# A change to a kernel

A Trainium2 kernel in raw Bass. Each change is traced through the code before it is run; then its result is given, and at the end why.

## The inputs

From the reference program:

~~~python
kernel_name = 'mk_seq_preln_d1_jaxref_r8_7d34bc'
_drawn_inputs = setup_inputs
def setup_inputs(seed: int=0):
    np.random.seed(seed)
    _w = jnp.asarray
    def _L0_attn_setup():
        import jax, jax.numpy as jnp
        import numpy as np
        key = jax.random.key(seed)
        k1, k2, k3 = jax.random.split(key, 3)
        N, S, D = (8, 256, 128)
        x = jax.random.normal(k1, (N, S, D), dtype=jnp.float32)
        std = np.sqrt(2.0 / D).astype(np.float32)
        w_lhs = jax.random.normal(k2, (1, 1, D), dtype=jnp.float32) * std
        w_rhs = jax.random.normal(k3, (1, 1, D), dtype=jnp.float32) * std
        return {'x': x, 'w_lhs': w_lhs, 'w_rhs': w_rhs}
    _L0_attn_in = _L0_attn_setup()
    def _L0_ffn_setup():
        import math
        import jax, jax.numpy as jnp
        import numpy as np
        TOP_K = 2
        _GELU_C = math.sqrt(2.0 / math.pi)
        def gelu_new(x):
            return 0.5 * x * (1.0 + jnp.tanh(_GELU_C * (x + 0.044715 * x * x * x)))
        key = jax.random.key(seed)
        ks = jax.random.split(key, 6)
        B, T, C, E, H = (2, 256, 128, 8, 512)
        s_in = 1.0 / math.sqrt(C)
        s_hid = 1.0 / math.sqrt(H)
        return {'x': jax.random.normal(ks[0], (B, T, C), dtype=jnp.float32), 'router_w': jax.random.normal(ks[1], (E, C), dtype=jnp.float32) * s_in, 'w_fc': jax.random.normal(ks[2], (E, C, H), dtype=jnp.float32) * s_in, 'b_fc': jax.random.normal(ks[3], (E, H), dtype=jnp.float32) * 0.02, 'w_proj': jax.random.normal(ks[4], (E, H, C), dtype=jnp.float32) * s_hid, 'b_proj': jax.random.normal(ks[5], (E, C), dtype=jnp.float32) * 0.02}
    _L0_ffn_in = _L0_ffn_setup()
    _d = {'L0_attn_x': _L0_attn_in['x'], 'L0_attn_w_lhs': _L0_attn_in['w_lhs'], 'L0_attn_w_rhs': _L0_attn_in['w_rhs'], 'L0_ffn_router_w': _L0_ffn_in['router_w'], 'L0_ffn_w_fc': _L0_ffn_in['w_fc'], 'L0_ffn_b_fc': _L0_ffn_in['b_fc'], 'L0_ffn_w_proj': _L0_ffn_in['w_proj'], 'L0_ffn_b_proj': _L0_ffn_in['b_proj']}
    _x0 = _d['L0_attn_x']
    _d['L0_attn_x'] = jax.random.normal(jax.random.fold_in(jax.random.key(seed), 1), (4, 1024, 128), dtype=_x0.dtype)
    del _x0
    return _d
def setup_inputs(seed=0):
    import zlib
    import numpy as np
    out = dict(_drawn_inputs(seed))
    spreads = {}
    factors = {'L0_ffn_b_fc': 6.116, 'L0_ffn_b_proj': 4.093}
    for name, (base, spread) in spreads.items():
        noise = np.random.default_rng([zlib.crc32(name.encode()), seed]).standard_normal(out[name].shape)
        drawn = base * np.exp(spread * noise) if base else spread * noise
        out[name] = jnp.asarray(drawn.astype(out[name].dtype))
    for name, factor in factors.items():
        out[name] = (out[name] * factor).astype(out[name].dtype)
    return out
~~~

## The kernel

This version passes the check below. Parts that the changes do not touch are left out, as marked.

~~~python
from contextlib import ExitStack
import concourse.bass as bass
from concourse import mybir
P = 128
F32 = mybir.dt.float32
F32R = mybir.dt.float32r
F16 = mybir.dt.float16
U32 = mybir.dt.uint32
I32 = mybir.dt.int32
ALU = mybir.AluOpType
ACT = mybir.ActivationFunctionType
AX_X = mybir.AxisListType.X
RMAX = bass.bass_isa.ReduceOp.max
EPS = 1e-5
TOP = 2.0 ** 14
def preln_attention_moe(nc, x, w_lhs, w_rhs, router_wT, w_fc, b_fc, w_proj, b_proj, out):
    NT = x.shape[1]
    D = x.shape[2]
    E = router_wT.shape[1]
    HID = w_fc.shape[2]
    HC = HID // P
    B = 4
    BT = NT // B
    S = BT * P
    N = NT * P
    K = 2
    ROW = D + 2
    H = 2
    W = H * P
    NB = 8
    NTILES = -(-((K * N + E * (W - 1)) // W) // NB) * NB
    EARLY = ((K * (N - S) - E * (W - 1)) // W) // NB * NB
    assert EARLY == 2 * NB
    NH = 4
    slots = nc.dram_tensor("slots", [E * N, ROW], F32, kind="Internal").ap()
    SPARE = K * N + E * W
    results = nc.dram_tensor("results", [SPARE + NTILES * W, D], F32, kind="Internal").ap()
    assert D == P and NT % (B * 8) == 0 and E == 8
    with ExitStack() as ctx:
        def sb(name, shape, dt):
            return ctx.enter_context(nc.sbuf_tensor(name, shape, dt))
        def sem(name):
            return ctx.enter_context(nc.semaphore(name))
        res = sb("res", [P, NT, D], F32)
        h_parts = sb("h_parts", [P, NT, 2 * D], F16)
        hT = sb("hT", [P, NT * P], F32)
# ... lines 47 to 57 left out
        row_sum = sb("row_sum", [P, NT], F32)
        inv_sum = sb("inv_sum", [P, 2], F32)
        att = sb("att", [P, 2, D], F32)
        w_d = sb("w_d", [P, 3], F32)
        ident = sb("ident", [P, P], F32)
        ident16 = sb("ident16", [P, P], F16)
        stats = sb("stats", [P, 2, BT, 6], F32)
        moments = sb("moments", [P, 2, BT, 2], F32)
        var_eps = sb("var_eps", [P, 2, BT], F32)
        rstd = sb("rstd", [P, 2, BT], F32)
        stats2 = sb("stats2", [P, 2, 6], F32)
        moments2 = sb("moments2", [P, 2, 2], F32)
        var2 = sb("var2", [P, 2, 1], F32)
        rstd2 = sb("rstd2", [P, 2, 1], F32)
        minus_half = sb("minus_half", [P, NT], F32)
        h2 = sb("h2", [P, 2, D], F32)
        h2_parts = hT[:, :].bitcast(F16).rearrange("p (t d) -> p t d", d=2 * D)
        h2T = sb("h2T", [P, 2, P], F32)
        raw_fc = sb("raw_fc", [P, E * HID], F32)
        raw_proj = sb("raw_proj", [P, E * HID], F32)
        wfc_hi = sb("wfc_hi", [P, E, HID], F16)
        wfc_lo = sb("wfc_lo", [P, E, HID], F16)
        wpr = sb("wpr", [P, E, HC, 2 * D], F16)
        bfc = sb("bfc", [P, E, HC], F32)
        bpr = sb("bpr", [P, E, D], F32)
        rwT = sb("rwT", [P, E], F32)
# ... lines 84 to 106 left out
        before = sb("before", [P, P], F16)
# ... lines 108 to 147 left out
        bank = [ctx.enter_context(nc.psum_tensor(f"bank{i}", [P, 512], F32)) for i in range(2)]
        sc_ps = ctx.enter_context(nc.psum_tensor("sc_ps", [P, 4, 512], F32))
        av_ps = ctx.enter_context(nc.psum_tensor("av_ps", [P, 2, 512], F32))
# ... lines 151 to 184 left out
        phi_made = sem("phi_made")
        plo_made = sem("plo_made")
        hi_turned = sem("hi_turned")
        lo_turned = sem("lo_turned")
        pThi_made = sem("pThi_made")
        pTlo_made = sem("pTlo_made")
        attended = sem("attended")
        inv_made = sem("inv_made")
        att_made = sem("att_made")
        res_made = sem("res_made")
        ln2_stats = sem("ln2_stats")
        ln2_moments = sem("ln2_moments")
        ln2_var = sem("ln2_var")
        ln2_rstd = sem("ln2_rstd")
        h2_made = sem("h2_made")
        h2hi_made = sem("h2hi_made")
        h2lo_made = sem("h2lo_made")
        h2_turned = sem("h2_turned")
        h2T_made = sem("h2T_made")
        routed = sem("routed")
        logits_out = sem("logits_out")
        gap_made = sem("gap_made")
        waited_apart = sem("waited_apart")
        peak_made = sem("peak_made")
        peaks_made = sem("peaks_made")
        dve_chain = sem("dve_chain")
        route_chain = sem("route_chain")
# ... lines 212 to 237 left out
        def par(u):
            return u % 2 if isinstance(u, int) else None
        N_CONSTS = 17
        block = ctx.enter_context(nc.Block())
        LAG = BT + 4
        assert NT - LAG == 2 * BT + 4
        def run_steps(eng, step):
            for u in range(LAG):
                step(u, u % 2, u % BT, u // BT)
            with eng.Fori(0, 2) as i:
                for j in range(BT):
                    at = (LAG + j) % BT
                    step(LAG + BT * i + j, j % 2, at, i + (LAG + j) // BT)
            for u in range(LAG + 2 * BT, NT):
                step(u, u % 2, u % BT, u // BT)
        PIECES = BT
        def piece(i):
            if i < PIECES:
                return (raw_fc[:, i * HID:(i + 1) * HID], wfc_hi[:, i, :], wfc_lo[:, i, :], 0)
            e = i - PIECES
            return (raw_proj[:, e * HID:(e + 1) * HID].rearrange("p (c d) -> p c d", c=HC), wpr[:, e, :, 0:D], wpr[:, e, :, D:2 * D], 1)
        def over(ap, n):
            return ap.unsqueeze(1).to_broadcast([P, n, E])
        def per(ap, n):
            return ap.unsqueeze(2).to_broadcast([P, n, E])
# ... lines 263 to 385 left out
        def pieces_at(u):
            return (u - 2,) if isinstance(u, int) and 2 <= u < 2 + PIECES else ()
        def peeled(eng, count, body):
            body(0)
            with eng.Fori(1, count) as i:
                body(i)
        def wait_apart(eng, sem, value):
            eng.wait_ge(sem, value)
            eng.sem_inc(waited_apart, 1)
        def later(i, least=1):
            return not isinstance(i, int) or i >= least
        def there(u):
            return not isinstance(u, int) or 0 <= u < NT
# ... lines 399 to 416 left out
        DIGIT = E.bit_length() - 1
        def no_experts(first):
            pass
        def expert_loader(engine, of):
            def load_digits(turn):
                return engine.value_load(turn_experts[0:1, bass.ds(turn, 1)], min_val=0, max_val=E ** NB - 1)
            def load_experts(first):
                if isinstance(first, int) and first == NTILES:
                    of.update({-2: of[NB - 2], -1: of[NB - 1]})
                    return
                turn = first // NB
                if isinstance(first, int) and first == 0:
                    digits = {0: load_digits(turn)}
                else:
                    digits = {-1: load_digits(turn - 1), 0: load_digits(turn)}
                for place in range(-2 if -1 in digits else 0, NB):
                    of[place] = (digits[place // NB] >> (DIGIT * (place % NB))) & (E - 1)
            return load_experts
        rank_ps = av_ps[:, 0, 3 * D + E:3 * D + E + (BT + 1) * E]
        def up_ps(a, c):
            return sc_ps[:, 2 * (a % 2) + c // 2, (c % 2) * W:(c % 2 + 1) * W]
        def tile_there(k):
            return not isinstance(k, int) or 0 <= k < NTILES
        @block.sync
        def _(sp):
            sp.dma_start(w_d[:, 0:1], w_lhs).then_inc(w_in, 16)
            sp.dma_start(w_d[:, 1:2], w_rhs).then_inc(w_in, 16)
            for b in range(B):
                sp.dma_start(res[:, b * BT:(b + 1) * BT, :], x[:, b * BT:(b + 1) * BT, :]).then_inc(x_in[b], 16)
            sp.dma_start(rwT[:, :], router_wT).then_inc(small_in, 16)
            sp.dma_start(bfc[:, :, :], b_fc).then_inc(small_in, 16)
# ... lines 448 to 453 left out
            def all_dispatched():
                for a in range(2):
                    sp.wait_ge(dispatched[a], 16 + 16 * K * (NT // 2))
                sp.wait_ge(table_made, 2)
            def load(k, a):
                start = sp.value_load(tile_start[0:1, bass.ds(k, 1)], min_val=0, max_val=E * N - W)
                if later(k, NB):
                    sp.wait_ge(returned[a], 16 * H * (k // NB))
                sp.dma_start(xs[a], slots[bass.ds(start, W), :].rearrange("(p h) r -> p h r", h=H)).then_inc(xs_in[a], 16)
# ... lines 463 to 469 left out
            for b in range(B):
                sp.wait_ge(added, b + 1)
                sp.dma_start(out[:, b * BT:(b + 1) * BT, :], res[:, b * BT:(b + 1) * BT, :]).then_inc(stored, 16)
            sp.wait_ge(stored, 16 * B)
        @block.gpsimd
        def _(pool):
            for m in (ident, ident16):
                pool.memset(m[:, :], 0.0).then_inc(consts, 1)
            pool.memset(minus_half[:, :], -0.5).then_inc(consts, 1)
            pool.iota(expert_id[:, :, :], pattern=[[0, BT], [1, E]], base=0, channel_multiplier=0,
                      allow_small_or_imprecise_dtypes=True).then_inc(consts, 1)
# ... lines 481 to 501 left out
            for m in (ident, ident16):
                pool.affine_select(out=m[:, :], in_=m[:, :], compare_op=ALU.not_equal, fill=1.0,
                                   base=0, pattern=[[-1, P]], channel_multiplier=1).then_inc(consts, 1)
            def scale(b):
                pool.wait_ge(var_made, b + 1)
                pool.tensor_tensor(rstd[:, b % 2, :], var_eps[:, b % 2, :], minus_half[:, 0:BT], ALU.pow).then_inc(rstd_made, 1)
            scale(0)
            for b in range(B):
                if b + 1 < B:
                    scale(b + 1)
                at = bass.ds(b * BT, BT)
                pool.wait_ge(h_made, (b + 1) * BT)
                pool.wait_ge(hhi_made, b + 1)
                pool.tensor_tensor(h_parts[:, at, D:2 * D], h_tile[:, b % 2, :, :], h_parts[:, at, 0:D], ALU.subtract).then_inc(hlo_made, 1)
            def scale_ln2(v, a):
                pool.wait_ge(ln2_var, v + 1)
                pool.tensor_tensor(rstd2[:, a, :], var2[:, a, :], minus_half[:, 0:1], ALU.pow).then_inc(ln2_rstd, 1)
            def step(u, a, j, b):
                if later(u, 2):
                    scale_ln2(u - 2, a)
                v = u + 1
                if there(v):
                    if later(v, 2):
                        pool.wait_ge(lo_turned, v - 1)
                    pool.wait_ge(phi_made, v + 1)
                    o = 1 - a
                    pool.tensor_tensor(prob_lo[:, o, :], prob[:, o, :], prob_hi[:, o, :], ALU.subtract).then_inc(plo_made, 1)
                if later(u, LAG):
                    dispatch(u - LAG, a)
                if isinstance(u, int) and u in (0, 1, 2):
                    low_part(u + 1)
                if isinstance(u, int) and u == 0:
                    pool.wait_ge(peak_made, 2)
                    pool.partition_all_reduce(peaks[:, 0:3], peak[:, 0:3], P, RMAX).then_inc(peaks_made, 1)
                for i in pieces_at(u - 1):
                    split_low_proj(i)
                if isinstance(u, int) and u == LAG - 4:
                    clear_empty()
                if isinstance(u, int) and u == LAG - 3:
                    number_empty()
                    store_empty(0)
                if isinstance(u, int) and u == LAG - 2:
                    store_empty(1)
                if isinstance(u, int) and u == LAG - 1:
                    for half in range(2):
                        pool.wait_ge(dispatched[half], 16)
            def low_part(b):
                cols = bass.ds(b * S, S)
                pool.wait_ge(hT_made, b + 1)
                pool.tensor_tensor(hT_lo[:, cols], hT[:, cols], hT_hi[:, cols].bitcast(F32), ALU.subtract).then_inc(hTlo_made, 1)
            def split_low_proj(i):
                raw, hi, lo, k = piece(PIECES + i)
                pool.wait_ge(wpr_scaled, i + 1)
                pool.wait_ge(wprhi_made, i + 1)
                pool.tensor_tensor(lo, raw, hi, ALU.subtract).then_inc(wpr_split, 1)
            EMPTY_PIECES = -(-E * H * ROW // HID)
            def clear_empty():
                pool.wait_ge(w_split, EMPTY_PIECES)
                pool.memset(empty, 0.0).then_inc(empty_made, 1)
            def number_empty():
                pool.wait_ge(empty_made, 1)
                pool.iota(empty[:, :, :, D], pattern=[[W, E], [1, H]], base=K * N, channel_multiplier=H,
                          allow_small_or_imprecise_dtypes=True).then_inc(empty_made, 1)
            def store_empty(half):
                pool.wait_ge(empty_made, 2)
                first = slots.rearrange("(e n) r -> e n r", e=E)[:, 0:W, :].rearrange("e (p h) r -> p e (h r)", h=H)
                of = slice(half * E // 2, (half + 1) * E // 2)
                pool.dma_start(first[:, of, :], empty[:, of, :, :].rearrange("p e h r -> p e (h r)")).then_inc(dispatched[half], 16)
            def dispatch(n, a):
                wait_apart(pool, stage_made, 3 * (n + 1))
                for k in range(K):
                    pool.indirect_dma_start(out=slots[:, :], out_offset=bass.IndirectOffsetOnAxis(ap=stage_slot[a][:, k:k + 1], axis=0),
                                            in_=stage[a][:, k, :], in_offset=None).then_inc(dispatched[a], 16)
            step(-1, 1, -1, 0)
            run_steps(pool, step)
# ... lines 577 to 582 left out
            def give_back(k, a):
                pool.wait_ge(row_made, k + 1)
                wait_apart(pool, gated_made, k + 1)
                for h in range(H):
                    pool.indirect_dma_start(out=results[:, :], out_offset=bass.IndirectOffsetOnAxis(ap=result_row[a][:, h:h + 1], axis=0),
                                            in_=gated[a][h], in_offset=None).then_inc(returned[a], 16)
            def step(k, a):
                if isinstance(k, int) and k < BT - 2:
                    dispatch(NT - BT + 2 + k, a % 2)
                if later(k, 3):
                    give_back(k - 3, (a - 3) % NB)
            run_tiles(pool, no_experts, step, 3, 0, lambda: None)
        @block.scalar
        def _(act):
# ... lines 597 to 606 left out
            def make_q(v, a):
                if later(v, 2):
                    act.wait_ge(scored, v - 1)
                    act.wait_ge(qlo_made, v - 1)
                cols = bass.ds(v * P, P)
                act.activation(q_hi[:, a, :], hT[:, cols], ACT.Copy, scale=w_d[:, 2:3]).then_inc(qhi_made, 1)
            def make_prob(v, a):
                act.wait_ge(max_made, v + 1)
                if isinstance(v, int) and v < 2:
                    act.wait_ge(hlo_made, B)
                    act.wait_ge(h_turned, B)
                if later(v, 2):
                    act.wait_ge(plo_made, v - 1)
                    act.wait_ge(hi_turned, v - 1)
                act.activation(prob[:, a, :], scores[a], ACT.Exp, bias=neg_max[:, a:a + 1],
                               accum_out=row_sum[:, bass.ds(v, 1)]).then_inc(prob_made, 1)
            def make_prob_hi(v, a):
                act.activation(prob_hi[:, a, :], scores[a], ACT.Exp, bias=neg_max[:, a:a + 1]).then_inc(phi_made, 1)
            def step(u, a, j, b):
                act.wait_ge(hi_turned, u + 1)
                if later(u, 2):
                    act.wait_ge(attended, u - 1)
                act.activation(probT_hi[:, a, :], turn_hi, ACT.Copy).then_inc(pThi_made, 1)
                if there(u + 2):
                    make_prob(u + 2, a)
                if later(u, 2):
                    copy_h2T(u - 2, a)
                if there(u + 2):
                    make_prob_hi(u + 2, a)
                if there(u + 4):
                    make_q(u + 4, a)
                for i in pieces_at(u):
                    split_high(i)
                    split_high_proj(i)
                if later(u, BT) and j == 3:
                    gate_exps(b - 1)
            def split_high(i):
                raw, hi, lo, k = piece(i)
                if i == 0:
                    act.wait_ge(scales_made, 1)
                act.activation(hi, raw, ACT.Copy, scale=scale_up[:, k:k + 1]).then_inc(whi_made, 1)
            def split_high_proj(i):
                raw, hi, lo, k = piece(PIECES + i)
                act.wait_ge(wpr_scaled, i + 1)
                act.activation(hi, raw, ACT.Copy).then_inc(wprhi_made, 1)
            def gate_exps(b):
                act.wait_ge(gap_made, b + 1)
                act.activation(gate2[:, :], gap[:, :], ACT.Exp).then_inc(gate_exp, 1)
            def copy_h2T(v, a):
                act.wait_ge(h2_turned, v + 1)
                if later(v, 2):
                    act.wait_ge(routed, v - 1)
                act.activation(h2_parts[:, v, 0:D], h2[:, a, :], ACT.Copy).then_inc(h2hi_made, 1)
                act.activation(h2T[:, a, :], av_ps[:, a, 2 * D:3 * D], ACT.Copy).then_inc(h2T_made, 1)
            make_q(0, 0)
            make_q(1, 1)
            make_prob(0, 0)
            make_prob_hi(0, 0)
            make_q(2, 0)
            make_prob(1, 1)
            make_prob_hi(1, 1)
            make_q(3, 1)
            run_steps(act, step)
            copy_h2T(NT - 2, 0)
            copy_h2T(NT - 1, 1)
            act.wait_ge(small_in, 48)
            expert = {}
            def copy_xT(k, a):
                act.wait_ge(xs_turned, k + 1)
                if later(k, NH):
                    act.wait_ge(fc_done, 2 * (k - NH + 1))
                act.activation(xT[:, a % NH, :], bank[a % 2][:, :].bitcast(F16)[:, 0:2 * W], ACT.Copy).then_inc(xT_made, 1)
            def gelu(k, a):
                e = expert[a]
                if later(k, NH):
                    act.wait_ge(hid_split, k - NH + 1)
                for c in range(HC):
                    if c % 2 == 0:
                        act.wait_ge(fc_done, k * 2 + c // 2 + 1)
                    act.activation(hid[:, a % NH, c, :], up_ps(a, c), ACT.Gelu_apprx_tanh,
                                   bias=bfc[:, e, c:c + 1], scale=scale_down[:, 0:1]).then_inc(gelu_done, 1)
            def gate(k, a):
                act.wait_ge(biased_made, k + 1)
                if later(k, NB):
                    act.wait_ge(returned[a], 16 * H * (k // NB))
                for h in range(H):
                    ins = act.activation(gated[a][h], biased[:, a % NH, h, :], ACT.Copy, scale=xs[a][:, h, D + 1:D + 2])
                ins.then_inc(gated_made, 1)
            def step(k, a):
                if tile_there(k + 1):
                    copy_xT(k + 1, (a + 1) % NB)
                if tile_there(k):
                    gelu(k, a)
                if later(k, 3):
                    gate(k - 3, (a - 3) % NB)
# ... lines 702 to 707 left out
        def _(pe):
# ... lines 709 to 730 left out
            def turn(u, a):
                for parts, to, made, copied, turned in ((prob_hi, turn_hi, phi_made, pThi_made, hi_turned),
                                                        (prob_lo, turn_lo, plo_made, pTlo_made, lo_turned)):
                    pe.wait_ge(made, u + 1)
                    if later(u):
                        pe.wait_ge(copied, u)
                    for t in range(BT):
                        mm = pe.transpose(to[:, t * P:(t + 1) * P], parts[:, a, t * P:(t + 1) * P], ident16[:, :])
                    mm.then_inc(turned, 1)
# ... lines 740 to 752 left out
            def step(u, a, j, b):
                if there(u + 2):
                    if j == BT - 2:
                        pe.wait_ge(hTlo_made, b + 2)
                    score(u + 2, a)
                if later(u, 3):
                    route(u - 3, 1 - a)
                if later(u, BT) and j == 4:
                    pe.wait_ge(att_made, u - 1)
                    rank_batch(b - 1)
                turn(u, a)
                if later(u):
                    attend(u - 1, 1 - a)
                if later(u, BT) and j == 4:
                    pe.wait_ge(ranks_kept, b)
                if later(u, 2):
                    turn_h2(u - 2, a)
            def rank_batch(b):
                pe.wait_ge(taken_made, b + 1)
                pe.matmul(rank_ps[:, :], before[:, :], taken[:, :, :].rearrange("p t e -> p (t e)"), start=True, stop=False,
                          skip_group_check=True)
                for t in range(BT):
                    later_tiles = rank_ps[:, (t + 1) * E:(BT + 1) * E].rearrange("p (t e) -> p t e", e=E)
                    mm = pe.matmul(later_tiles, ones16[:, :], taken[:, t:t + 1, :].to_broadcast([P, BT - t, E]), start=False,
                                   stop=(t == BT - 1), skip_group_check=True)
                mm.then_inc(ranked, 1)
            def turn_h2(v, a):
                pe.wait_ge(h2_made, v + 1)
                pe.transpose(av_ps[:, a, 2 * D:3 * D], h2[:, a, :], ident[:, :]).then_inc(h2_turned, 1)
            def route(v, a):
                pe.wait_ge(h2T_made, v + 1)
                pe.matmul(av_ps[:, a, 3 * D:3 * D + E], h2T[:, a, :], rwT[:, :], start=True, stop=True).then_inc(routed, 1)
# ... lines 785 to 797 left out
            def turn_slots(k, a):
                pe.wait_ge(xs_in[a], 16 * (k // NB + 1))
                if later(k, 2):
                    pe.wait_ge(xT_made, k - 1)
                o = bank[a % 2][:, :].bitcast(F16)
                for part in range(2):
                    for h in range(H):
                        x = xs[a][:, h, :].bitcast(F16)[:, part * D:(part + 1) * D]
                        mm = pe.transpose(o[:, part * W + h * P:part * W + (h + 1) * P], x, ident16[:, :])
                mm.then_inc(xs_turned, 1)
# ... lines 808 to 834 left out
            def step(k, a):
                if tile_there(k + 1):
                    turn_slots(k + 1, (a + 1) % NB)
                if tile_there(k):
                    up(k, a)
                if later(k, 2):
                    down(k - 2, (a - 2) % NB, expert[a - 2])
# ... lines 842 to 848 left out
        def _(dve):
            dve.wait_ge(w_in, 32)
            dve.tensor_tensor(w_d[:, 2:3], w_d[:, 0:1], w_d[:, 1:2], ALU.mult).then_inc(w_made, 1)
            def take_stats(b):
                dve.wait_ge(x_in[b], 16)
# ... lines 854 to 862 left out
                dve.wait_ge(moments_made, b + 1)
                dve.tensor_scalar(var_eps[:, b % 2, :], moments[:, b % 2, :, 1], EPS, None, ALU.add).then_inc(var_made, 1)
            def normalise(b):
                dve.wait_ge(rstd_made, b + 1)
                if b >= 2:
                    dve.wait_ge(h_turned, b - 1)
                    dve.wait_ge(hhi_made, b - 1)
                    dve.wait_ge(hlo_made, b - 1)
                for t in range(BT):
                    dve.tensor_scalar(h_tile[:, b % 2, t, :], res[:, b * BT + t, :], moments[:, b % 2, t, 0:1],
                                      rstd[:, b % 2, t:t + 1], ALU.subtract, ALU.mult).then_inc(h_made, 1)
            def low_part(b):
                cols = bass.ds(b * S, S)
                dve.wait_ge(hT_made, b + 1)
                dve.tensor_tensor(hT_lo[:, cols], hT[:, cols], hT_hi[:, cols].bitcast(F32), ALU.subtract).then_inc(hTlo_made, 1)
            take_stats(0)
            take_stats(1)
# ... lines 880 to 887 left out
            def link(ins):
                chain[0] += 1
                ins.then_inc(dve_chain, 1)
                dve.wait_ge(dve_chain, chain[0])
            def find_peaks(i):
                raw, _, _, k = piece(i)
                flat = (raw_fc, raw_proj)[k][:, (i % PIECES) * HID:(i % PIECES + 1) * HID]
                if i == 0:
                    dve.wait_ge(wfc_in, 16)
                if i == PIECES:
                    dve.wait_ge(wpr_in, 16)
                dve.tensor_reduce(piece_peak[:, k, i % PIECES:i % PIECES + 1], flat, AX_X, ALU.max,
                                  apply_absolute_value=True).then_inc(piece_peaks, 1)
            def join_peaks():
                dve.wait_ge(piece_peaks, 2 * PIECES)
                dve.tensor_reduce(peak[:, 0:2], piece_peak[:, :, :], AX_X, ALU.max).then_inc(peak_made, 1)
                dve.wait_ge(small_in, 48)
                dve.tensor_reduce(peak[:, 2:3], bfc[:, :, :].rearrange("p e c -> p (e c)"), AX_X, ALU.max,
                                  apply_absolute_value=True).then_inc(peak_made, 1)
            def find_scales():
                dve.wait_ge(peaks_made, 1)
                link(dve.scalar_tensor_tensor(out=peaks[:, 2:3], in0=peaks[:, 0:1], scalar=float(D) ** 0.5 * D * 1.01,
                                              in1=peaks[:, 2:3], op0=ALU.mult, op1=ALU.add))
                link(dve.tensor_scalar(peaks[:, 0:3], peaks[:, 0:3], 2.0 ** -90, 2.0 ** 100, ALU.max, ALU.min))
                link(dve.tensor_scalar(pow2[:, :].bitcast(U32), peaks[:, 0:3].bitcast(U32), 0x7F800000, None, ALU.bitwise_and))
                link(dve.reciprocal(scale_up[:, :], pow2[:, :]))
                link(dve.tensor_scalar(scale_up[:, :], scale_up[:, :], TOP, None, ALU.mult))
                dve.sem_inc(scales_made, 1)
                link(dve.tensor_scalar(scale_down[:, 0:3], pow2[:, :], 1.0 / TOP, None, ALU.mult))
                link(dve.tensor_tensor(scale_down[:, 3:4], scale_down[:, 1:2], scale_down[:, 2:3], ALU.mult))
            def scale_proj(i):
                raw, hi, lo, k = piece(PIECES + i)
                dve.tensor_scalar(raw, raw, scale_up[:, k:k + 1], None, ALU.mult).then_inc(wpr_scaled, 1)
            def split_low(i):
                raw, hi, lo, k = piece(i)
                dve.wait_ge(whi_made, i + 1)
                dve.scalar_tensor_tensor(out=lo, in0=raw, scalar=scale_up[:, k:k + 1], in1=hi,
                                         op0=ALU.mult, op1=ALU.subtract).then_inc(w_split, 1)
            def split_q(v, a):
                dve.wait_ge(qhi_made, v + 1)
                dve.scalar_tensor_tensor(out=q_lo[:, a, :], in0=hT[:, bass.ds(v * P, P)], scalar=w_d[:, 2:3],
                                         in1=q_hi[:, a, :].bitcast(F32), op0=ALU.mult, op1=ALU.subtract).then_inc(qlo_made, 1)
            def split_h2(v, a):
                dve.wait_ge(h2hi_made, v + 1)
                dve.tensor_tensor(h2_parts[:, v, D:2 * D], h2[:, a, :], h2_parts[:, v, 0:D], ALU.subtract).then_inc(h2lo_made, 1)
            def row_max(v, a):
                dve.wait_ge(scored, v + 1)
                if later(v, 2):
                    dve.wait_ge(phi_made, v - 1)
                dve.tensor_reduce(neg_max[:, a:a + 1], scores[a], AX_X, ALU.max, negate=True).then_inc(max_made, 1)
            def invert(v, a):
                dve.wait_ge(prob_made, v + 1)
                dve.reciprocal(inv_sum[:, a:a + 1], row_sum[:, bass.ds(v, 1)]).then_inc(inv_made, 1)
            def add_attention(v, a):
                dve.wait_ge(inv_made, v + 1)
                dve.wait_ge(attended, v + 1)
                dve.scalar_tensor_tensor(out=att[:, a, :], in0=av_ps[:, a, 0:D], scalar=inv_sum[:, a:a + 1],
                                         in1=res[:, v, :], op0=ALU.mult, op1=ALU.add).then_inc(res_made, 1)
            def add_attention_low(v, a):
                dve.wait_ge(res_made, v + 1)
                dve.scalar_tensor_tensor(out=res[:, v, :], in0=av_ps[:, a, D:2 * D], scalar=inv_sum[:, a:a + 1],
                                         in1=att[:, a, :], op0=ALU.mult, op1=ALU.add).then_inc(att_made, 1)
            def take_stats2(v, a):
                wait_apart(dve, att_made, v + 1)
                dve.bn_stats(stats2[:, a, :], res[:, v, :]).then_inc(ln2_stats, 1)
            def take_moments2(v, a):
                wait_apart(dve, ln2_stats, v + 1)
                dve.bn_aggr(moments2[:, a, :], stats2[:, a, :]).then_inc(ln2_moments, 1)
            def take_var2(v, a):
                dve.wait_ge(ln2_moments, v + 1)
                dve.tensor_scalar(var2[:, a, :], moments2[:, a, 1:2], EPS, None, ALU.add).then_inc(ln2_var, 1)
            def make_h2(v, a):
                dve.wait_ge(ln2_rstd, v + 1)
                if later(v, 2):
                    dve.wait_ge(h2lo_made, v - 1)
                    dve.wait_ge(h2_turned, v - 1)
                dve.tensor_scalar(h2[:, a, :], res[:, v, :], moments2[:, a, 0:1], rstd2[:, a, :],
                                  ALU.subtract, ALU.mult).then_inc(h2_made, 1)
            def keep_logits(v, a):
                dve.wait_ge(routed, v + 1)
                dve.tensor_copy(logits[:, v, :], av_ps[:, a, 3 * D:3 * D + E]).then_inc(logits_out, 1)
            def bc(ap):
                return ap.unsqueeze(2).to_broadcast([P, BT, E])
            LINKS = 16
            done = [0]
            def route_link(b, ins):
                done[0] += 1
                ins.then_inc(route_chain, 1)
                dve.wait_ge(route_chain, b * LINKS + done[0])
            def note(ins):
                chain[0] += 1
                ins.then_inc(dve_chain, 1)
            def settle():
                dve.wait_ge(dve_chain, chain[0])
            early_table = make_table(dve, note, settle, True)
            PICKS = 12
            LATE_STEPS = 26
            def pick_link(b, n):
# ... lines 986 to 995 left out
                elif n in (3, 9):
                    ins = dve.scalar_tensor_tensor(out=p[:, :, :], in0=p[:, :, :], scalar=-2.0 * E, in1=expert_id[:, :, :],
                                                   op0=ALU.mult, op1=ALU.add)
                elif n in (4, 10):
                    ins = dve.tensor_reduce(first_id[:, :], p[:, :, :], AX_X, ALU.min)
                elif n in (5, 11):
                    ins = dve.tensor_tensor(p[:, :, :], p[:, :, :], bc(first_id[:, :]), ALU.is_equal)
                elif n == 6:
                    ins = dve.scalar_tensor_tensor(out=lg[:, :, :], in0=p[:, :, :], scalar=-3e38, in1=lg[:, :, :],
                                                   op0=ALU.mult, op1=ALU.add)
                else:
                    dve.tensor_tensor(gap[:, :], best[:, :, 1], best[:, :, 0], ALU.subtract).then_inc(gap_made, 1)
                    dve.tensor_tensor(taken[:, 0:BT, :], pick[0][:, :, :], pick[1][:, :, :], ALU.add).then_inc(taken_made, 1)
                    return
                ins.then_inc(route_chain, 1)
            def keep_ranks(b):
                dve.wait_ge(ranked, b + 1)
                dve.tensor_tensor(rank[:, :, :], rank_ps[:, 0:BT * E].rearrange("p (t e) -> p t e", e=E),
                                  next_slot[:, :].unsqueeze(1).to_broadcast([P, BT, E]), ALU.add).then_inc(ranks_made, 1)
                dve.wait_ge(ranks_made, b + 1)
                dve.tensor_tensor(next_slot[:, :], next_slot[:, :], rank_ps[:, BT * E:(BT + 1) * E], ALU.add).then_inc(ranks_kept, 1)
            def find_slots(b):
                at = bass.ds(b * BT, BT)
                done[0] = PICKS
                dve.wait_ge(gate_exp, b + 1)
                route_link(b, dve.tensor_scalar(gate_sum[:, :], gate2[:, :], 1.0, None, ALU.add))
                route_link(b, dve.reciprocal(gates[:, :, 0], gate_sum[:, :]))
                dve.tensor_tensor(gates[:, :, 1], gates[:, :, 0], gate2[:, :], ALU.mult).then_inc(slots_made, 1)
                for k in range(K):
                    route_link(b, dve.tensor_tensor(pick[k][:, :, :], pick[k][:, :, :], rank[:, :, :], ALU.mult))
                for k in range(K):
                    ins = dve.tensor_reduce(slot_f[:, :, k], pick[k][:, :, :], AX_X, ALU.add)
                ins.then_inc(slots_made, 1)
                dve.wait_ge(slots_made, 4 * b + 2)
# ... lines 1030 to 1034 left out
            def fill_stage(n, a):
                dve.wait_ge(dispatched[a], 16 + 16 * K * (n // 2))
                dve.tensor_copy(stage[a][:, :, D:ROW], meta[:, n, :, :]).then_inc(stage_made, 1)
                dve.tensor_copy(stage_slot[a][:, :], slot[:, n, :]).then_inc(stage_made, 1)
                dve.tensor_copy(stage[a][:, :, :].bitcast(F16)[:, :, 0:2 * D],
                                h2_parts[:, n, :].unsqueeze(1).to_broadcast([P, K, 2 * D])).then_inc(stage_made, 1)
            def step(u, a, j, b):
                routed_here = later(u, BT) and j == 2
                def choose(n):
                    if routed_here:
                        pick_link(b - 1, n)
                    if isinstance(u, int) and (u > NT - 4 or u == NT - 4 and n > 4):
                        next(early_table, None)
                if later(u, 3):
                    keep_logits(u - 3, 1 - a)
                if routed_here:
                    dve.wait_ge(logits_out, u - 2)
                choose(0)
                if there(u + 2):
                    row_max(u + 2, a)
                choose(1)
                if later(u, 2):
                    make_h2(u - 2, a)
                if later(u):
                    invert(u - 1, 1 - a)
                if there(u + 3):
                    split_q(u + 3, 1 - a)
                for i in pieces_at(u):
                    scale_proj(i)
                choose(2)
                if later(u, LAG) and j != 4:
                    fill_stage(u - LAG, a)
                choose(3)
                if later(u, 3):
                    split_h2(u - 3, 1 - a)
# ... lines 1070 to 1081 left out
                choose(6)
                if later(u):
                    add_attention(u - 1, 1 - a)
                    choose(7)
                    add_attention_low(u - 1, 1 - a)
                    choose(8)
                    take_stats2(u - 1, 1 - a)
                    for i in pieces_at(u - 1):
                        split_low(i)
                    choose(9)
                    take_moments2(u - 1, 1 - a)
                    choose(10)
                    take_var2(u - 1, 1 - a)
                choose(11)
                choose(12)
                if isinstance(u, int) and u == 0:
                    for i in range(11, 2 * PIECES):
                        find_peaks(i)
                    join_peaks()
                if isinstance(u, int) and u == 1:
                    find_scales()
            dve.wait_ge(consts, N_CONSTS)
            split_q(0, 0)
            split_q(1, 1)
            for i in range(5):
                find_peaks(i)
            row_max(0, 0)
            find_peaks(5)
            row_max(1, 1)
            split_q(2, 0)
            for i in range(6, 11):
                find_peaks(i)
            run_steps(dve, step)
            fill_stage(NT - LAG + 1, 1)
            keep_logits(NT - 3, 1)
            make_h2(NT - 2, 0)
            invert(NT - 1, 1)
            add_attention(NT - 1, 1)
            add_attention_low(NT - 1, 1)
            take_stats2(NT - 1, 1)
            take_moments2(NT - 1, 1)
            take_var2(NT - 1, 1)
            split_h2(NT - 3, 1)
            make_h2(NT - 1, 1)
            keep_logits(NT - 2, 0)
            for n in range(NT - LAG + 2, NT - BT):
                fill_stage(n, n % 2)
            split_h2(NT - 2, 0)
            for _ in early_table:
                pass
            keep_logits(NT - 1, 1)
            split_h2(NT - 1, 1)
            dve.wait_ge(logits_out, NT)
            for n in range(PICKS + 1):
                pick_link(B - 1, n)
            keep_ranks(B - 1)
# ... lines 1138 to 1144 left out
            def keep_rows(k, a):
                dve.wait_ge(xs_in[a], 16 * (k // NB + 1))
                if later(k, NB):
                    dve.wait_ge(returned[a], 16 * H * (k // NB))
                dve.tensor_tensor(result_row[a][:, :], xs[a][:, :, D], spare_row[:, k, :], ALU.max).then_inc(row_made, 1)
            def split_hidden(k, a):
                dve.wait_ge(gelu_done, (k + 1) * HC)
                if later(k, NH):
                    dve.wait_ge(proj_done, k - NH + 1)
                h = hid[:, a % NH, :, :].rearrange("p c n -> p (c n)")
                hi = hid_hi[:, a % NH, :, :].rearrange("p c n -> p (c n)")
                dve.tensor_scalar(hi, h, scale_up[:, 2:3], None, ALU.mult).then_inc(split_hi, 1)
            def split_hidden_low(k, a):
                h = hid[:, a % NH, :, :].rearrange("p c n -> p (c n)")
                hi = hid_hi[:, a % NH, :, :].rearrange("p c n -> p (c n)")
                lo = hid_lo[:, a % NH, :, :].rearrange("p c n -> p (c n)")
                dve.wait_ge(split_hi, k + 1)
                dve.scalar_tensor_tensor(out=lo, in0=h, scalar=scale_up[:, 2:3], in1=hi,
                                         op0=ALU.mult, op1=ALU.subtract).then_inc(hid_split, 1)
            def add_bias(k, a, of):
                e = of
                dve.wait_ge(proj_done, k + 1)
                if later(k, NH):
                    dve.wait_ge(gated_made, k - NH + 1)
                o = av_ps[:, a % 2, :].rearrange("p (h s d) -> p h s d", h=H, s=2)
                y = biased[:, a % NH, :, :]
                dve.scalar_tensor_tensor(out=y, in0=o[:, :, 0, :], scalar=scale_down[:, 3:4],
                                         in1=bpr[:, bass.ds(e, 1), :].to_broadcast([P, H, D]), op0=ALU.mult, op1=ALU.add).then_inc(bias_added, 1)
            def add_cross(k, a):
                o = av_ps[:, a % 2, :].rearrange("p (h s d) -> p h s d", h=H, s=2)
                y = biased[:, a % NH, :, :]
                dve.wait_ge(bias_added, k + 1)
                dve.scalar_tensor_tensor(out=y, in0=o[:, :, 1, :], scalar=scale_down[:, 3:4],
                                         in1=y, op0=ALU.mult, op1=ALU.add).then_inc(biased_made, 1)
            def step(k, a):
                if isinstance(k, int) and k < BT - 2:
                    fill_stage(NT - BT + 2 + k, a % 2)
                if isinstance(k, int) and k < BT:
                    for _ in range(2):
                        next(late_table, None)
                if isinstance(k, int) and k == BT:
                    for _ in late_table:
                        pass
                if tile_there(k):
                    keep_rows(k, a)
                if later(k, 2):
                    add_bias(k - 2, (a - 2) % NB, expert[a - 2])
                if tile_there(k):
                    split_hidden(k, a)
                if later(k, 2):
                    add_cross(k - 2, (a - 2) % NB)
                if tile_there(k):
                    split_hidden_low(k, a)
            run_tiles(dve, expert_loader(dve, expert), step, 2, 0, lambda: dve.wait_ge(table_made, 2))
            for b in range(B):
# ... lines 1200 to 1202 left out
                dve.wait_ge(results_in[b], 16)
                dve.tensor_tensor(r, r, both[:, :, 0, :], ALU.add).then_inc(summed, 1)
                dve.wait_ge(summed, b + 1)
                dve.tensor_tensor(r, r, both[:, :, 1, :], ALU.add).then_inc(added, 1)
_INS = ['L0_attn_x', 'L0_attn_w_lhs', 'L0_attn_w_rhs', 'L0_ffn_router_w', 'L0_ffn_w_fc', 'L0_ffn_b_fc',
        'L0_ffn_w_proj', 'L0_ffn_b_proj']
def kernel(**inputs):
# ... lines 1210 to 1228 left out
    for name, a in laid.items():
        a = _np.ascontiguousarray(a)
        arrays[f"in_{name}_dram"] = a
        args.append(nc.dram_tensor(f"in_{name}_dram", a.shape, _mybir.dt.from_np(a.dtype), kind="ExternalInput").ap())
    out = nc.dram_tensor("out_0_dram", laid["x"].shape, _mybir.dt.float32, kind="ExternalOutput").ap()
# ... lines 1234 to 1238 left out
~~~

## The check

Each version is built for the chip and then run in the instruction-level simulator with its race detector on. The run must end, and the outputs must be finite and agree with the reference within bounds. A version can fail by a data race, a semaphore race, a deadlock, NaN or inf, wrong values, a read of memory that it has not written, or a refusal by the build. The simulator fills memory that was never written with NaN and refuses most reads of bytes that still belong to an earlier tile.

## Change 1, to the kernel above

~~~diff
--- before.py
+++ after.py
@@ -67,7 +67,7 @@
         rstd = sb("rstd", [P, 2, BT], F32)
         stats2 = sb("stats2", [P, 2, 6], F32)
         moments2 = sb("moments2", [P, 2, 2], F32)
-        var2 = sb("var2", [P, 2, 1], F32)
+        shift2 = sb("shift2", [P, 2, 1], F32)
         rstd2 = sb("rstd2", [P, 2, 1], F32)
         minus_half = sb("minus_half", [P, NT], F32)
         h2 = sb("h2", [P, 2, D], F32)
@@ -194,8 +194,8 @@
         res_made = sem("res_made")
         ln2_stats = sem("ln2_stats")
         ln2_moments = sem("ln2_moments")
-        ln2_var = sem("ln2_var")
         ln2_rstd = sem("ln2_rstd")
+        ln2_shift = sem("ln2_shift")
         h2_made = sem("h2_made")
         h2hi_made = sem("h2hi_made")
         h2lo_made = sem("h2lo_made")
@@ -514,8 +514,13 @@
                 pool.wait_ge(hhi_made, b + 1)
                 pool.tensor_tensor(h_parts[:, at, D:2 * D], h_tile[:, b % 2, :, :], h_parts[:, at, 0:D], ALU.subtract).then_inc(hlo_made, 1)
             def scale_ln2(v, a):
-                pool.wait_ge(ln2_var, v + 1)
-                pool.tensor_tensor(rstd2[:, a, :], var2[:, a, :], minus_half[:, 0:1], ALU.pow).then_inc(ln2_rstd, 1)
+                wait_apart(pool, ln2_moments, v + 1)
+                if later(v, 2):
+                    wait_apart(pool, h2_made, v - 1)
+                pool.tensor_scalar(rstd2[:, a, :], moments2[:, a, 1:2], EPS, -0.5, ALU.add, ALU.pow).then_inc(ln2_rstd, 1)
+                pool.wait_ge(ln2_rstd, v + 1)
+                pool.scalar_tensor_tensor(out=shift2[:, a, :], in0=moments2[:, a, 0:1], scalar=-1.0, in1=rstd2[:, a, :],
+                                          op0=ALU.mult, op1=ALU.mult).then_inc(ln2_shift, 1)
             def step(u, a, j, b):
                 if later(u, 2):
                     scale_ln2(u - 2, a)
@@ -626,6 +631,7 @@
                 act.wait_ge(hi_turned, u + 1)
                 if later(u, 2):
                     act.wait_ge(attended, u - 1)
+                    make_h2(u - 2, a)
                 act.activation(probT_hi[:, a, :], turn_hi, ACT.Copy).then_inc(pThi_made, 1)
                 if there(u + 2):
                     make_prob(u + 2, a)
@@ -652,6 +658,12 @@
             def gate_exps(b):
                 act.wait_ge(gap_made, b + 1)
                 act.activation(gate2[:, :], gap[:, :], ACT.Exp).then_inc(gate_exp, 1)
+            def make_h2(v, a):
+                act.wait_ge(ln2_shift, v + 1)
+                if later(v, 2):
+                    act.wait_ge(h2lo_made, v - 1)
+                    act.wait_ge(h2_turned, v - 1)
+                act.activation(h2[:, a, :], res[:, v, :], ACT.Identity, bias=shift2[:, a, :], scale=rstd2[:, a, :]).then_inc(h2_made, 1)
             def copy_h2T(v, a):
                 act.wait_ge(h2_turned, v + 1)
                 if later(v, 2):
@@ -667,7 +679,9 @@
             make_prob_hi(1, 1)
             make_q(3, 1)
             run_steps(act, step)
+            make_h2(NT - 2, 0)
             copy_h2T(NT - 2, 0)
+            make_h2(NT - 1, 1)
             copy_h2T(NT - 1, 1)
             act.wait_ge(small_in, 48)
             expert = {}
@@ -953,16 +967,6 @@
             def take_moments2(v, a):
                 wait_apart(dve, ln2_stats, v + 1)
                 dve.bn_aggr(moments2[:, a, :], stats2[:, a, :]).then_inc(ln2_moments, 1)
-            def take_var2(v, a):
-                dve.wait_ge(ln2_moments, v + 1)
-                dve.tensor_scalar(var2[:, a, :], moments2[:, a, 1:2], EPS, None, ALU.add).then_inc(ln2_var, 1)
-            def make_h2(v, a):
-                dve.wait_ge(ln2_rstd, v + 1)
-                if later(v, 2):
-                    dve.wait_ge(h2lo_made, v - 1)
-                    dve.wait_ge(h2_turned, v - 1)
-                dve.tensor_scalar(h2[:, a, :], res[:, v, :], moments2[:, a, 0:1], rstd2[:, a, :],
-                                  ALU.subtract, ALU.mult).then_inc(h2_made, 1)
             def keep_logits(v, a):
                 dve.wait_ge(routed, v + 1)
                 dve.tensor_copy(logits[:, v, :], av_ps[:, a, 3 * D:3 * D + E]).then_inc(logits_out, 1)
@@ -1053,8 +1057,6 @@
                 if there(u + 2):
                     row_max(u + 2, a)
                 choose(1)
-                if later(u, 2):
-                    make_h2(u - 2, a)
                 if later(u):
                     invert(u - 1, 1 - a)
                 if there(u + 3):
@@ -1091,7 +1093,6 @@
                     choose(9)
                     take_moments2(u - 1, 1 - a)
                     choose(10)
-                    take_var2(u - 1, 1 - a)
                 choose(11)
                 choose(12)
                 if isinstance(u, int) and u == 0:
@@ -1114,15 +1115,12 @@
             run_steps(dve, step)
             fill_stage(NT - LAG + 1, 1)
             keep_logits(NT - 3, 1)
-            make_h2(NT - 2, 0)
             invert(NT - 1, 1)
             add_attention(NT - 1, 1)
             add_attention_low(NT - 1, 1)
             take_stats2(NT - 1, 1)
             take_moments2(NT - 1, 1)
-            take_var2(NT - 1, 1)
             split_h2(NT - 3, 1)
-            make_h2(NT - 1, 1)
             keep_logits(NT - 2, 0)
             for n in range(NT - LAG + 2, NT - BT):
                 fill_stage(n, n % 2)
~~~

### Trace

1. Hunks in order.
- `var2` becomes `shift2`, the same shape [P, 2, 1], so no space changes.
- Semaphore `ln2_var` goes and `ln2_shift` comes, so the count is unchanged.
- Pool `scale_ln2` now reads `moments2`, writes `rstd2`, then writes `shift2`, with waits on `ln2_moments`, `h2_made` and `ln2_rstd`.
- ACT `step` calls `make_h2(u - 2, a)` before the `probT_hi` copy, and a new ACT `make_h2` writes `h2`.
- The ACT tail gains `make_h2(NT - 2, 0)` and `make_h2(NT - 1, 1)`.
- DVE loses `take_var2`, `make_h2` and all their calls.

2. Arithmetic and operands. The old result was `(res - mean) * rstd`. The new one is `Identity(rstd*res + shift)` with shift = `-1.0 * mean * rstd`, which is the same value. Pool computes `(var + EPS) ** -0.5` with two immediates. ALU.pow already runs on Pool in `scale`, and everything here is SBUF fp32, so GpSimd's PSUM ban is not touched. The Trainium skill's ScalarE page says an activation computes func(scale*in + bias) with per-partition [P, 1] pointers allowed, and names identity among the cheap functions carried in every table set. `shift2[:, a, :]` and `rstd2[:, a, :]` are [P, 1]. No printed rule refuses Pool's `scalar_tensor_tensor`; a little doubt about the builder remains.

3. First trips. Here NT = 32, BT = 8, LAG = 12.
- Pool `step(-1)`, 0 and 1 skip `scale_ln2`.
- At u = 2, v = 0: Pool waits `ln2_moments >= 1`, which DVE gives in step 1 through `take_moments2(0, 0)`. It skips the `h2_made` wait, raises `ln2_rstd` to 1, waits for 1 and raises `ln2_shift` to 1.
- ACT step 2 waits `ln2_shift >= 1`, writes `h2[:, 0]` and raises `h2_made` to 1. PE's `turn_h2(0, 0)` waits for that.
- At u = 4, v = 2: Pool waits `h2_made >= 1`, raised in ACT step 2. ACT waits `h2lo_made >= 1`, given by `split_h2(0)` in DVE step 3, and `h2_turned >= 1`, given in PE step 2. All come from earlier steps.

4. Does the new early wait on ACT close a cycle? ACT step u holds back `pThi_made = u + 1` until Pool begins step u.
- Pool must have finished step u-1. Its `prob_lo(u)` needs `phi_made >= u + 1`, from ACT step u-2, and `lo_turned >= u - 1`, from PE step u-2. `split_low_proj(u-4)` there needs `wprhi_made` from ACT step u-2.
- Pool's `dispatch(u-1-LAG)` needs DVE's stage in step u-1. At j = 4 that place is partly left out. The printed ranking inputs are `gate_exps` at the end of ACT's j = 3 step, and `rank_batch`, which PE issues before `turn`.
- Pool also needs `ln2_moments >= u - 1`, from DVE step u-1. That follows `attended >= u - 1`, which ACT itself has already waited for.
- In DVE step u-1, `split_h2(u-4)` needs `h2hi_made >= u - 3`, from ACT step u-2. `row_max(u+1)` needs `scored`, from PE step u-1.
- PE step u-1 ends with `turn_h2(u-3)`, which needs ACT step u-1's `make_h2`. That one follows PE's `turn(u-1)`, which raises `hi_turned` to u.

Every arrow goes to an earlier step or an earlier place in the step. No cycle appears in the printed lines.

5. Middle trip with a symbolic step, for example u = 16, v = 14, a = 0. `later` is true for an expression. Pool waits `ln2_moments >= 15` and `h2_made >= 13`. ACT waits `ln2_shift >= 15`, `h2lo_made >= 13` and `h2_turned >= 13`. The two Pool waits are issued with `wait_apart`, whose counter nothing printed waits on. Each semaphore waited on has one incrementing engine.

6. Can DVE overwrite `moments2[:, a]` while Pool still reads it? `take_moments2(v)` has no wait on `ln2_shift`. It runs in DVE step u = v + 1. Earlier in that step `split_h2(u - 3)` is `split_h2(v - 2)`, with `dve.wait_ge(h2hi_made, v + 1)` at its own index, so the count is v - 1. That count comes from `copy_h2T(v-2)`, which waited `h2_turned`, which waited `h2_made`, which waited `ln2_shift >= v - 1`. Both Pool reads of tile v-2 are therefore complete. In the DVE tail, `keep_logits(NT - 3, 1)` precedes `take_moments2(NT - 1, 1)` and gives the same chain through `routed` and `h2T_made`.

7. `rstd2` and `shift2` reuse. The readers for v-2 are ACT's `make_h2(v-2)` and Pool's own shift instruction. Pool's `wait_apart(pool, h2_made, v - 1)` stands after both. The skill's GPSIMD page warns that consecutive Pool instructions are no barrier across cores; the read of the fresh `rstd2` has `pool.wait_ge(ln2_rstd, v + 1)` before it.

8. `h2` and `res`. The `h2[:, a]` readers for v-2 are DVE `split_h2`, PE `turn_h2` and ACT's own high-part copy. `h2lo_made >= v - 1` covers the first and, through `h2hi_made`, the third; `h2_turned >= v - 1` covers PE. ACT's copy of a new `h2` follows `h2_turned`, which follows `h2_made`, so same-engine visibility is waited for. `res[:, v]` is written before `att_made`; `take_stats2` waits on that, and moments and shift follow, so ACT reads finished data. The late additions to `res` come after all routing.

9. Waits removed with the DVE blocks.
- `take_var2` waited `ln2_moments`, proving that `bn_aggr(v)` had read `stats2[:, a]`. Before `take_stats2(v+2)`, `split_h2(v)` in the same step, or `keep_logits(NT - 3, 1)` in the DVE tail, waits a chain that contains Pool's `ln2_moments >= v + 1`. It closes.
- DVE `make_h2` waited `h2lo_made`, which made DVE's own low parts visible to `fill_stage`. ACT now waits it, and DVE learns through later `h2hi_made` and `routed` waits. `fill_stage(u - 12)` is far behind. `split_h2(NT-3)` is covered by ACT's `make_h2(NT-1)`, then `keep_logits(NT-1)`.

10. PSUM. `turn_h2(u-2, a)` writes bank a of `av_ps`. DVE's last reads there, `add_attention_low(u-2)` and `keep_logits(u-4, a)`, precede `take_moments2(u-2)` on DVE's in-order queue, and that feeds `h2_made`. `rank_ps` in bank 0 still has `pe.wait_ge(ranks_kept, b)`. Waits inside `attend` are left out, but `attend(u-1)` precedes `turn_h2(u-2)`, so the moved wait lies after it.

11. Last trips. ACT ends step 31 with tile 29, then runs `make_h2(30)`, copy, `make_h2(31)`, copy. `make_h2(31)` needs `h2lo_made >= 30`, from `split_h2(29)`, already fed by ACT step 31. DVE's `keep_logits(30)` needs `copy_h2T(30)`, already issued. Pool's tail calls are left out; the old DVE tail needed both `scale_ln2` results before its later fills, and the new DVE tail keeps that sequence.

12. Weighing. No fault is found. The riskiest new access is Pool's read of `moments2` against DVE's unguarded rewrite, closed by `split_h2`'s `dve.wait_ge(h2hi_made, v + 1)` earlier in the same step. What doubt is left lies in the builder's view of the new Pool operations and in the omitted Pool tail. The forecast is a pass.

Verdict before the run: it passes the check (chance of passing: 85 in 100).

### Result

The version was refused by the build.

~~~text
AssertionError: tensor_scalar on nc.gpsimd: op0=add and op1=pow must each be one of bypass, add, subtract, mult, max, min, is_equal, is_gt, is_ge, is_le, is_lt, the Pool engine's TENSOR_SCALAR op set (neuron-cc: NCC_IXCG966 "Instruction engine check failed (Pool)"; a bit-vector op pair is a Vector-engine-only form there, NCC_IBIR766). not_equal and the bit-vector ops run on nc.vector.tensor_scalar; divide, pow, mod and abs_max on neither engine's tensor_scalar
  line 581, in _: run_steps(pool, step)
  line 246, in run_steps: step(u, u % 2, u % BT, u // BT)
  line 526, in step: scale_ln2(u - 2, a)
  line 520, in scale_ln2: pool.tensor_scalar(rstd2[:, a, :], moments2[:, a, 1:2], EPS, -0.5, ALU.add, ALU.pow).then_inc(ln2_rstd, 1)
~~~

## Trying a fix

The build refuses `pool.tensor_scalar(rstd2[:, a, :], moments2[:, a, 1:2], EPS, -0.5, ALU.add, ALU.pow)` in `scale_ln2`: Pool's `tensor_scalar` takes `add` but not `pow`. The change set this off by folding DVE's EPS addition and Pool's old `tensor_tensor` power into one instruction; `pow` in `scale` is the `tensor_tensor` form. One repair makes the sum one instruction and the power a `tensor_tensor` with `minus_half`, the power waiting for its Pool input. Doing both in `rstd2` keeps the work off DVE and needs no new tensor or semaphore. The `scalar_tensor_tensor` next to it is a form that no printed Pool line uses elsewhere. It is split likewise, into a `tensor_scalar` by -1.0 and a `tensor_tensor` product. `ln2_rstd` then rises by three per tile, and only Pool's printed lines wait on it.

~~~diff
--- before.py
+++ after.py
@@ -518,8 +518,10 @@
                 if later(v, 2):
                     wait_apart(pool, h2_made, v - 1)
-                pool.tensor_scalar(rstd2[:, a, :], moments2[:, a, 1:2], EPS, -0.5, ALU.add, ALU.pow).then_inc(ln2_rstd, 1)
-                pool.wait_ge(ln2_rstd, v + 1)
-                pool.scalar_tensor_tensor(out=shift2[:, a, :], in0=moments2[:, a, 0:1], scalar=-1.0, in1=rstd2[:, a, :],
-                                          op0=ALU.mult, op1=ALU.mult).then_inc(ln2_shift, 1)
+                pool.tensor_scalar(rstd2[:, a, :], moments2[:, a, 1:2], EPS, None, ALU.add).then_inc(ln2_rstd, 1)
+                pool.tensor_scalar(shift2[:, a, :], moments2[:, a, 0:1], -1.0, None, ALU.mult).then_inc(ln2_rstd, 1)
+                pool.wait_ge(ln2_rstd, 3 * v + 2)
+                pool.tensor_tensor(rstd2[:, a, :], rstd2[:, a, :], minus_half[:, 0:1], ALU.pow).then_inc(ln2_rstd, 1)
+                pool.wait_ge(ln2_rstd, 3 * v + 3)
+                pool.tensor_tensor(shift2[:, a, :], shift2[:, a, :], rstd2[:, a, :], ALU.mult).then_inc(ln2_shift, 1)
             def step(u, a, j, b):
                 if later(u, 2):
~~~

Both `tensor_scalar` calls now use operations named in the permitted set, and `pow` returns to the `tensor_tensor` form already used by `scale`. The counts 3v + 2 and 3v + 3 cover both inputs before each use. `h2_made` still protects both buffers from tile v - 2, and `ln2_shift` still rises once per tile. Risk remains in the omitted Pool tail, a possible hidden use of `ln2_rstd`, and synchronization that the first build never reached. A pass is likely. Chance of passing: 84 in 100.

The patched version passed the check.

The run confirms that both `tensor_scalar` calls and both `tensor_tensor` calls build on Pool, and that the order holds under the race detector; it was not run on a chip. The patch cures the refusal and keeps the shift and ACT's `make_h2`. It gives up the two-instruction form on Pool. No run tried `scalar_tensor_tensor` alone, so the need to split it is unproven. The `EPS` addition could also have returned to DVE.

## Why change 1 failed

The rule comes from the message: an operation must be in the set of the instruction form that carries it, on the engine that issues it. Before the change DVE added `EPS` into `var2`, and Pool took the power of that tensor against a constant tile, a form that builds. The build stopped at the first call of `scale_ln2`, so no semaphore order plays a part.

On a chip. The build refuses this version, so no program exists and nothing reaches a chip.

The trace in hindsight. Step 2 went wrong. It wrote "ALU.pow already runs on Pool in `scale`" and let that cover the new line, but `scale` uses `tensor_tensor` and the new line is a `tensor_scalar`. Permission for an op was assumed to carry from one instruction to another.

The printed code held a hint: the kernel keeps a constant tile `minus_half`, which the printed lines use only to feed pow as a second tensor, and leaves the `EPS` add to DVE, though two immediates would have been shorter.

The same step passed `scalar_tensor_tensor` on Pool because "No printed rule refuses" it, which closes nothing; no printed Pool line of the starting kernel uses that instruction, and no run shows whether it builds there. Step 12 kept only a vague doubt about the new Pool operations, and the verdict still gave 85.

The riskiest access named, Pool's read of `moments2`, remains in the patched version, and `split_h2`'s wait still orders it there in the steps, as `keep_logits(NT - 3, 1)` does in the DVE tail. The semaphore steps were not what failed. Step 11 said too much of the DVE tail, though: before the fills that follow `keep_logits(NT - 2, 0)` the old tail waited for `ln2_rstd` of the last tile in `make_h2(NT - 1, 1)`, and no printed wait of the new tail requires the last tile's `scale_ln2` before those fills. That requirement is dropped, not kept; it had no part in the refusal.

To carry over. When a change moves an ALU op into a different instruction form or to a different engine, check the op against that form's own op set on that engine. The message names pow as refused in the `tensor_scalar` of the Vector engine as well as in Pool's. A pow that builds in `tensor_tensor` says nothing about pow in `tensor_scalar`.
